# Complete hand-synchronised kernel for gated cross-attention with a ternary-weight gated FFN

A Trainium2 kernel in raw Bass, reviewed for correctness before it was run.

## The reference

~~~python
import numpy as np
import jax
import jax.numpy as jnp
def _softmax(x, axis=-1):
    return jax.nn.softmax(x, axis=axis)
def _gelu(x):
    return jax.nn.gelu(x, approximate=True)
def _silu(x):
    return jax.nn.silu(x)
def _sigmoid(x):
    return jax.nn.sigmoid(x)
def _layernorm(x, axis=-1, eps=1e-05):
    m = jnp.mean(x, axis=axis, keepdims=True)
    v = jnp.var(x, axis=axis, keepdims=True)
    return (x - m) / jnp.sqrt(v + eps)
def _scatter_add(tgt, idx, src, axis=0):
    return tgt.at[idx].add(src)
def _segment_sum(src, seg, n):
    return jax.ops.segment_sum(src, seg, n)
kernel_name = 'mk_flamingo_gated_d1_seqx_r4_e0b8fb'
def setup_inputs(seed: int=0):
    np.random.seed(seed)
    _w = jnp.asarray
    def _rec_inputs():
        import jax
        import jax.numpy as jnp
        _rk = jax.random.key(seed)
        x = -0.000125 + 0.9999 * jax.random.normal(jax.random.fold_in(_rk, 1), (8, 512, 512), jnp.float32)
        _lenS = 512 - jax.random.randint(jax.random.fold_in(_rk, 7), (8,), 0, max(1, 512 // 4) + 1, jnp.int32)
        _lenS2 = 1601 - jax.random.randint(jax.random.fold_in(_rk, 8), (8,), 0, max(1, 1601 // 4) + 1, jnp.int32)
        _ctx_2048P = jax.random.normal(jax.random.fold_in(_rk, 11), (8, 16, 512), jnp.float32)
        _ctx_2048c = jax.random.dirichlet(jax.random.fold_in(_rk, 511), 0.3 * jnp.ones((16,), jnp.float32), (8, 1601))
        _ctx_2048t = jnp.einsum('bsk,bkd->bsd', _ctx_2048c, _ctx_2048P)
        _ctx_2048t = _ctx_2048t * jax.lax.rsqrt(jnp.mean(jnp.square(_ctx_2048t)) + 1e-12) * 0.953939
        ctx_2048 = -0.000514642 + 1.00011 * (_ctx_2048t + 0.3 * jax.random.normal(jax.random.fold_in(_rk, 611), (8, 1601, 512), jnp.float32))
        _validS = jnp.arange(512)[None, :] < _lenS[:, None]
        _validS2 = jnp.arange(1601)[None, :] < _lenS2[:, None]
        _causal = jnp.tril(jnp.ones((512, 512), dtype=bool))
        mask_BxS2_bk0 = jnp.logical_not(jnp.broadcast_to(_validS2[:, :], (8, 1601)))
        _g = jax.random.normal(jax.random.fold_in(_rk, 9001), (2, 1), jnp.float32)
        _g = jnp.sign(_g) * jnp.maximum(jnp.abs(_g), 1.0) + (_g == 0) * 1.0
        g_xattn = _g[0]
        g_ffn = _g[1]
        return (x, ctx_2048, mask_BxS2_bk0, g_xattn, g_ffn)
    x, ctx_2048, mask_BxS2_bk0, g_xattn, g_ffn = _rec_inputs()
    def _L0_xattn_setup():
        import jax, jax.numpy as jnp
        import numpy as np
        key = jax.random.key(seed)
        k1, k2, k3 = jax.random.split(key, 3)
        B, S, D, M = (8, 512, 512, 128)
        hidden_states = jax.random.normal(k1, (B, S, D), dtype=jnp.float32)
        memory_tokens = jax.random.normal(k2, (B, M, D), dtype=jnp.float32)
        memory_mask = jax.random.randint(k3, (B, M), 0, 2).astype(jnp.bool_)
        return {'hidden_states': hidden_states, 'memory_tokens': memory_tokens, 'memory_mask': memory_mask}
    _L0_xattn_all = _L0_xattn_setup()
    _L0_xattn_in = {k: v for k, v in _L0_xattn_all.items() if k in ()}
    del _L0_xattn_all
    def _L0_ffn_setup():
        import jax, jax.numpy as jnp
        import numpy as np
        EPS = 1e-05
        def _quant_weight(w):
            scale = jnp.mean(jnp.abs(w)) + EPS
            wq = jnp.clip(jnp.round(w / scale), -1.0, 1.0)
            return (wq, scale)
        def _quant_act(x):
            s = jnp.max(jnp.abs(x), axis=-1, keepdims=True) / 127.0 + EPS
            xq = jnp.clip(jnp.round(x / s), -128.0, 127.0)
            return (xq, s)
        def _qlinear(x, w):
            wq, ws = _quant_weight(w)
            xq, xs = _quant_act(x)
            y = jnp.einsum('bsi,oi->bso', xq, wq)
            return y * xs * ws
        key = jax.random.key(seed)
        k1, k2, k3, k4 = jax.random.split(key, 4)
        H, I = (512, 2048)
        x = jax.random.normal(k1, (4, 1024, H), dtype=jnp.float32)
        w_gate = jax.random.normal(k2, (I, H), dtype=jnp.float32) * (1.0 / np.sqrt(H))
        w_up = jax.random.normal(k3, (I, H), dtype=jnp.float32) * (1.0 / np.sqrt(H))
        w_down = jax.random.normal(k4, (H, I), dtype=jnp.float32) * (1.0 / np.sqrt(I))
        return {'x': x, 'w_gate': w_gate, 'w_up': w_up, 'w_down': w_down}
    _L0_ffn_all = _L0_ffn_setup()
    _L0_ffn_in = {k: v for k, v in _L0_ffn_all.items() if k in ('w_gate', 'w_up', 'w_down')}
    del _L0_ffn_all
    return {'x': x, 'ctx_2048': ctx_2048, 'mask_BxS2_bk0': mask_BxS2_bk0, 'g_xattn': g_xattn, 'g_ffn': g_ffn, 'L0_ffn_w_gate': _L0_ffn_in['w_gate'], 'L0_ffn_w_up': _L0_ffn_in['w_up'], 'L0_ffn_w_down': _L0_ffn_in['w_down']}
def reference(x, ctx_2048, mask_BxS2_bk0, g_xattn, g_ffn, L0_ffn_w_gate, L0_ffn_w_up, L0_ffn_w_down):
    import jax
    import jax.numpy as jnp
    def _L0_xattn_ref(hidden_states, memory_tokens, memory_mask):
        import jax, jax.numpy as jnp
        import numpy as np
        B, S, D = hidden_states.shape
        scale = 1.0 / jnp.sqrt(jnp.asarray(D, hidden_states.dtype))
        scores = jnp.einsum('bsd,bmd->bsm', hidden_states, memory_tokens) * scale
        neg_inf = jnp.asarray(-1e+30, scores.dtype)
        scores = jnp.where(memory_mask[:, None, :], scores, neg_inf)
        attn = jax.nn.softmax(scores, axis=-1)
        readout = jnp.einsum('bsm,bmd->bsd', attn, memory_tokens)
        valid_b = jnp.any(memory_mask, axis=-1)
        out = jnp.where(valid_b[:, None, None], readout, jnp.zeros_like(readout))
        return out
    def _L0_ffn_ref(x, w_gate, w_up, w_down):
        import jax, jax.numpy as jnp
        import numpy as np
        EPS = 1e-05
        def _quant_weight(w):
            scale = jnp.mean(jnp.abs(w)) + EPS
            wq = jnp.clip(jnp.round(w / scale), -1.0, 1.0)
            return (wq, scale)
        def _quant_act(x):
            s = jnp.max(jnp.abs(x), axis=-1, keepdims=True) / 127.0 + EPS
            xq = jnp.clip(jnp.round(x / s), -128.0, 127.0)
            return (xq, s)
        def _qlinear(x, w):
            wq, ws = _quant_weight(w)
            xq, xs = _quant_act(x)
            y = jnp.einsum('bsi,oi->bso', xq, wq)
            return y * xs * ws
        gate = jax.nn.silu(_qlinear(x, w_gate))
        up = _qlinear(x, w_up)
        return _qlinear(gate * up, w_down)
    x = x + jnp.tanh(g_xattn[0]) * _L0_xattn_ref(_layernorm(x, axis=-1), ctx_2048, mask_BxS2_bk0)
    x = x + jnp.tanh(g_ffn[0]) * _L0_ffn_ref(_layernorm(x, axis=-1), L0_ffn_w_gate, L0_ffn_w_up, L0_ffn_w_down)
    return x
_drawn_inputs = setup_inputs
def setup_inputs(seed=0):
    import zlib
    import numpy as np
    out = dict(_drawn_inputs(seed))
    spreads = {}
    factors = {}
    for name, (base, spread) in spreads.items():
        noise = np.random.default_rng([zlib.crc32(name.encode()), seed]).standard_normal(out[name].shape)
        drawn = base * np.exp(spread * noise) if base else spread * noise
        out[name] = jnp.asarray(drawn.astype(out[name].dtype))
    for name, factor in factors.items():
        out[name] = (out[name] * factor).astype(out[name].dtype)
    return out
~~~

## The kernel

A first version; none has passed the check yet.

The kernel runs the whole block in raw Bass on five engine queues, with every semaphore placed by hand. Masked-out context chunks are skipped at run time: live chunks are compacted into slots, each engine loads the live count, nested If/Else blocks run only those slots, and the Else arms top up the semaphores so counts are the same for every batch. Attention uses split float32r products for accuracy. Weights are staged in the part of `xr` not yet needed, ternarised and transposed during the first three batches, and a software-pipelined int8-style FFN follows.

~~~python
from contextlib import ExitStack
import concourse.bass as bass
from concourse import mybir
F32 = mybir.dt.float32
F32R = mybir.dt.float32r
BF16 = mybir.dt.bfloat16
I32 = mybir.dt.int32
U8 = mybir.dt.uint8
ALU = mybir.AluOpType
ACT = mybir.ActivationFunctionType
AX = mybir.AxisListType
NB = 8
NT = 4
T = NB * NT
D = 512
DC = D // 128
M = 1601
NS = 13
HEAD = M - 12 * 128
I = 2048
EPS = 1e-5
SCALE = float(D) ** -0.5
NEG = 1e30
MAGIC = 12582912.0
GUESS = 1597463007.0
class Sem:
    def __init__(self, h):
        self.h, self.n = h, 0
class Queues:
    def __init__(self, names):
        self.q = {n: [] for n in names}
        self.open = {n: [] for n in names}
        self.live = {}
    def op(self, eng, fn, waits=(), inc=None, by=1):
        def run(e):
            for s, v in waits:
                if v > 0:
                    e.wait_ge(s.h, v)
            ins = fn(e)
            if inc is not None:
                ins.then_inc(inc.h, by)
        self.q[eng].append(run)
        if inc is not None:
            inc.n += by
    def plain(self, eng, fn):
        self.q[eng].append(fn)
    def begin(self, eng, j):
        def run(e):
            cm = e.If(self.live[eng] > j)
            cm.__enter__()
            self.open[eng].append(cm)
        self.q[eng].append(run)
    def other(self, eng, body):
        def close(e):
            self.open[eng].pop().__exit__(None, None, None)
            cm = e.Else()
            cm.__enter__()
            self.open[eng].append(cm)
        def end(e):
            self.open[eng].pop().__exit__(None, None, None)
        self.q[eng].append(close)
        body()
        self.q[eng].append(end)
def flamingo(nc, x, ctxt, mask, gx, gf, wg_d, wu_d, wd_d, ident_d, lower_d, slots_d, rows_d, out):
    ctx_rows = ctxt.rearrange("b m d -> (b m) d")
    x_t = x.rearrange("b (t p) d -> b p t d", p=128)
    out_t = out.rearrange("b (t p) d -> (b t) p d", p=128)
    with ExitStack() as ctx:
        def sb(name, shape, dt):
            return ctx.enter_context(nc.sbuf_tensor(name, shape, dt))
        def sem(name):
            return Sem(ctx.enter_context(nc.semaphore(name)))
        xr = sb("xr", [128, T, D], F32)
        wg = sb("wg", [128, 16, DC, 128], BF16)
        wu = sb("wu", [128, 16, DC, 128], BF16)
        wd = sb("wd", [128, 16, D], BF16)
        S = sb("S", [128, NS, 512], F32)
        kr1 = sb("kr1", [128, 2, D], F32)
        kr2 = sb("kr2", [128, 2, D], F32)
        wqn = sb("wqn", [128, 2048], BF16)
        junk = sb("junk", [128, 2048], BF16)
        dg = sb("dg", [128, NT, 128], F32)
        xn = sb("xn", [128, 2, D], F32)
        ident = sb("ident", [128, 128], F32)
        ones = sb("ones", [128, 128], F32)
        onesr = sb("onesr", [128, 2], F32R)
        mk = sb("mk", [104, 128], U8)
        fl = sb("fl", [104, 1], F32)
        slotc = sb("slotc", [128, NS], F32)
        mT = sb("mT", [128, NB, NS], F32)
        pf = sb("pf", [128, 2, NB, NS], F32)
        bias = sb("bias", [128, NB * NS], F32)
        rI = sb("rI", [1, NB * NS], I32)
        nI = sb("nI", [1, NB], I32)
        vld = sb("vld", [128, NB], F32)
        g2 = sb("g2", [1, 2], F32)
        tg = sb("tg", [128, 2], F32)
        mx = sb("mx", [128, NB, NT, NS], F32)
        bmx = sb("bmx", [128, NT], F32)
        bst = sb("bst", [128, NT, 6], F32)
        mv = sb("mv", [128, 2, NT, 2], F32)
        nw = sb("nw", [128, 4, NT], F32)
        rst = sb("rst", [128, 2, NT], F32)
        fo = sb("fo", [128, 2, NT], F32)
        wacc = sb("wacc", [128, 12], F32)
        wsum = sb("wsum", [128, 3], F32)
        wtot = sb("wtot", [128, 3], F32)
        ws = sb("ws", [128, 3], F32)
        thr = sb("thr", [128, 3, 2], F32)
        cw = sb("cw", [128, 3], F32)
        am = sb("am", [128, T], F32)
        xs = sb("xs", [128, T], F32)
        xi = sb("xi", [128, T], F32)
        sg_ = sb("sg_", [128, T, 2], F32)
        hm = sb("hm", [128, T], F32)
        hs = sb("hs", [128, T], F32)
        hi = sb("hi", [128, T], F32)
        hf = sb("hf", [128, T], F32)
        magic = sb("magic", [128, 2], F32)
        P = ctx.enter_context(nc.psum_tensor("P", [128, 8, 512], F32))
        with ExitStack() as part:
            def sb(name, shape, dt):
                return part.enter_context(nc.sbuf_tensor(name, shape, dt))
            xT = sb("xT", [128, 2, DC, 512], F32R)
            xTh, xTl = xT[:, 0], xT[:, 1]
            kTh = sb("kTh", [128, 2, DC, 128], F32R)
            kTl = sb("kTl", [128, 2, DC, 128], F32R)
            knh = sb("knh", [128, 2, D], F32R)
            knl = sb("knl", [128, 2, D], F32R)
            ph = sb("ph", [128, 2, 512], F32R)
            pl = sb("pl", [128, 2, 512], F32R)
        with ExitStack() as part:
            hq = sb("hq", [128, 2, 2048], BF16)
            hqT = sb("hqT", [128, 2, 16, 128], BF16)
        Sf = S[:, :, :].rearrange("p a b -> p (a b)")
        E = Sf[:, 0:NB * NS * NS].rearrange("p (b j c) -> p b j c", b=NB, j=NS)
        EM = Sf[:, 1536:1536 + NB * NS * NS].rearrange("p (b j c) -> p b j c", b=NB, j=NS)
        ER = Sf[0:1, 3072:3072 + NB * NS * NS].rearrange("p (b j c) -> p b j c", b=NB, j=NS)
        fb = Sf[0:104, 4608:4736]
        mkf = Sf[0:104, 4736:4864]
        lower = Sf[0:104, 4864:5072]
        rowc = Sf[0:1, 5072:5176]
        rS = Sf[0:1, 5176:5280]
        mS = Sf[:, 5280:5384]
        h = Sf[:, 0:4096].rearrange("p (r n) -> p r n", r=2)
        sg = Sf[:, 4096:6144].rearrange("p (r n) -> p r n", r=4)
        xq = wqn[:, 0:1024].rearrange("p (r n) -> p r n", r=2)
        xqT = junk[:, 0:1536].rearrange("p (r c n) -> p r c n", r=3, c=DC)
        O = [0, 1, 2, 3]
        KT, ST, TB, SUM = 4, [5, 7], 6, 7
        c_in, c_mk0, c_mk, c_g = sem("c_in"), sem("c_mk0"), sem("c_mk"), sem("c_g")
        c_one = sem("c_one")
        c_v, c_pe = sem("c_v"), sem("c_pe")
        c_tab, c_tg = sem("c_tab"), sem("c_tg")
        s_x = [sem(f"s_x{b}") for b in range(NB)]
        s_wl = [sem(f"s_wl{c}") for c in range(4)]
        s_ab, s_ws, s_wa, s_wq, s_wt, s_vw = (sem(n) for n in ("s_ab", "s_ws", "s_wa", "s_wq", "s_wt", "s_vw"))
        s_st_, s_pn, s_rs = sem("s_st_"), sem("s_pn"), sem("s_rs")
        s_xn = sem("s_xn")
        s_kt, s_h, s_l = sem("s_kt"), sem("s_h"), sem("s_l")
        s_k1 = [sem(f"s_k1_{j}") for j in range(NS)]
        s_k2 = [sem(f"s_k2_{j}") for j in range(NS)]
        s_qk, s_ss, s_tt, s_mx = (sem(n) for n in ("s_qk", "s_ss", "s_tt", "s_mx"))
        s_bx, s_dg, s_bm = sem("s_bx"), sem("s_dg"), sem("s_bm")
        s_kc, s_kn, s_sub, s_ex, s_pc, s_p, s_pv = (
            sem(n) for n in ("s_kc", "s_kn", "s_sub", "s_ex", "s_pc", "s_p", "s_pv"))
        s_fi, s_fin = sem("s_fi"), sem("s_fin")
        b_v, b_xn, b_xi, b_xr, b_xq = (sem(n) for n in ("b_v", "b_xn", "b_xi", "b_xr", "b_xq"))
        b_xt = [sem(f"b_xt{i}") for i in range(3)]
        b_g, b_u, b_sg, b_hh, b_hm, b_hr, b_hq = (
            sem(n) for n in ("b_g", "b_u", "b_sg", "b_hh", "b_hm", "b_hr", "b_hq"))
        b_ht = [sem(f"b_ht{i}") for i in range(2)]
        b_d, b_y = sem("b_d"), sem("b_y")
        s_out = sem("s_out")
        Q = Queues(["sp", "act", "dve", "pe", "pool"])
        op = Q.op
        op("sp", lambda e: e.dma_start(ident[:, :], ident_d), inc=c_in, by=16)
        op("sp", lambda e: e.dma_start(lower[:, :], lower_d), inc=c_in, by=16)
        op("sp", lambda e: e.dma_start(slotc[:, :], slots_d), inc=c_in, by=16)
        op("sp", lambda e: e.dma_start(rowc[:, :], rows_d), inc=c_in, by=16)
        op("sp", lambda e: e.dma_start(xr[:, 0:NT, :], x_t[0]), inc=s_x[0], by=16)
        def stage(c):
            return xr[:, 16 + 4 * c:20 + 4 * c, :]
        def stage_rows(c):
            return stage(c).rearrange("p t d -> p (t d)")
        def load_chunk(k):
            m, c = divmod(k, 4)
            if m < 2:
                w = (wg_d, wu_d)[m][512 * c:512 * c + 512, :].rearrange("(t p) d -> p t d", p=128)
                dst = stage(c)
            else:
                w, dst = wd_d[128 * c:128 * c + 128, :], stage_rows(c)
            op("sp", lambda e: e.dma_start(dst, w), waits=[(s_wq, k - 3)], inc=s_wl[c], by=16)
        for k in range(4):
            load_chunk(k)
        op("pool", lambda e: e.memset(mk[:, :], 0), inc=c_mk0)
        op("pool", lambda e: e.memset(ones[:, :], 1.0), inc=c_one)
        op("pool", lambda e: e.memset(mx[:, :, :, :], -3e38), inc=c_one)
        op("pool", lambda e: e.memset(magic[:, 0:1], MAGIC), inc=c_one)
        op("pool", lambda e: e.memset(magic[:, 1:2], -MAGIC), inc=c_one)
        for b in range(NB):
            op("act", lambda e, b=b: e.dma_start(
                mk[12 * b:12 * b + 12, :], mask[b, HEAD:M].rearrange("(c m) -> c m", m=128)),
               waits=[(c_mk0, 1)] if b == 0 else [], inc=c_mk, by=16)
        op("act", lambda e: e.dma_start(mk[96:104, 0:HEAD], mask[:, 0:HEAD]), inc=c_mk, by=16)
        op("act", lambda e: e.dma_start(g2[:, 0:1], gx.rearrange("(a n) -> a n", a=1)), inc=c_g, by=16)
        op("act", lambda e: e.dma_start(g2[:, 1:2], gf.rearrange("(a n) -> a n", a=1)), inc=c_g, by=16)
        def dv(fn, waits=()):
            op("dve", fn, waits=list(waits) + [(c_v, c_v.n)], inc=c_v)
        dv(lambda e: e.tensor_copy(mkf[:, :], mk[:, :]), [(c_mk, 144)])
        dv(lambda e: e.tensor_reduce(fl[:, :], mkf[:, :], AX.X, ALU.max))
        dv(lambda e: e.tensor_scalar(fb, ones[0:104, :], fl[:, 0:1], None, ALU.mult), [(c_one, 1)])
        op("pe", lambda e: e.transpose(P[:, TB, 0:104], mkf[:, :], ident[0:104, 0:104]),
           waits=[(c_v, 3), (c_in, 64)], inc=c_pe)
        op("pe", lambda e: e.matmul(P[:, 5, 0:208], fb, lower[:, :], start=True, stop=True), inc=c_pe)
        op("pe", lambda e: e.matmul(P[:, 7, 0:2], ones[0:1, :], g2[:, :], start=True, stop=True),
           waits=[(c_g, 32)], inc=c_pe)
        op("act", lambda e: e.activation(tg[:, :], P[:, 7, 0:2], ACT.Tanh), waits=[(c_pe, 3)], inc=c_tg)
        op("act", lambda e: e.activation(onesr[:, :], ones[:, 0:2], ACT.Copy), waits=[(c_one, 1)], inc=c_tg)
        dv(lambda e: e.tensor_copy(mT[:, :, 0:12], P[:, TB, 0:96].rearrange("p (b c) -> p b c", b=NB)), [(c_pe, 1)])
        dv(lambda e: e.tensor_copy(mT[:, :, 12], P[:, TB, 96:104]))
        dv(lambda e: e.tensor_copy(pf[:, :, :, :], P[:, 5, 0:208].rearrange("p (a b c) -> p a b c", a=2, b=NB)),
           [(c_pe, 2)])
        dv(lambda e: e.tensor_scalar(vld[:, :], pf[:, 0, :, 12], 1.0, tg[:, 0:1], ALU.min, ALU.mult), [(c_tg, 1)])
        dv(lambda e: e.tensor_copy(nI[:, :], pf[0:1, 0, :, 12]))
        dv(lambda e: e.tensor_tensor(pf[:, 0], pf[:, 0], pf[:, 1], ALU.mult))
        for b in range(NB):
            op("dve", lambda e, b=b: e.tensor_tensor(
                E[:, b], pf[:, 0, b, :].unsqueeze(1).broadcast_to([128, NS, NS]),
                slotc[:, :].unsqueeze(2).broadcast_to([128, NS, NS]), ALU.is_equal),
               waits=[(c_v, c_v.n)] if b == 0 else [])
        for b in range(NB):
            dv(lambda e, b=b: e.tensor_tensor(
                EM[:, b], E[:, b], mT[:, b, :].unsqueeze(1).broadcast_to([128, NS, NS]), ALU.mult))
        for b in range(NB):
            dv(lambda e, b=b: e.tensor_tensor(
                ER[:, b], E[0:1, b],
                rowc[:, NS * b:NS * b + NS].unsqueeze(1).broadcast_to([1, NS, NS]), ALU.mult))
        dv(lambda e: e.tensor_reduce(mS[:, :], EM.rearrange("p b j c -> p (b j) c"), AX.X, ALU.add))
        dv(lambda e: e.tensor_reduce(rS[:, :], ER.rearrange("p b j c -> p (b j) c"), AX.X, ALU.add))
        dv(lambda e: e.tensor_scalar(bias[:, :], mS[:, :], 1.0, NEG, ALU.subtract, ALU.mult))
        op("dve", lambda e: e.tensor_copy(rI[:, :], rS[:, :]), waits=[(c_v, c_v.n)], inc=c_tab)
        def load_live(eng, b):
            def run(e):
                e.wait_ge(c_tab.h, 1)
                Q.live[eng] = e.value_load(nI[0:1, b:b + 1], min_val=0, max_val=NS)
            Q.plain(eng, run)
        def fill(eng, sems, count):
            def run(e):
                e.drain().then_inc(sems[0].h, count)
                for s in sems[1:]:
                    e.sem_inc(s.h, count)
            Q.plain(eng, run)
        norms = [0]
        def stats(b, ready):
            r = norms[0] % 2
            norms[0] += 1
            free = norms[0] - 2
            for t in range(NT):
                op("dve", lambda e, t=t: e.bn_stats(bst[:, t, :], xr[:, NT * b + t, :]),
                   waits=ready if t == 0 else [], inc=s_st_)
            for t in range(NT):
                op("dve", lambda e, t=t: e.bn_aggr(mv[:, r, t, :], bst[:, t, :]),
                   waits=[(s_st_, s_st_.n)] if t == 0 else [], inc=s_st_ if t < NT - 1 else s_st_)
            done = s_st_.n
            def pn(fn, first=False, inc=None):
                op("pool", fn, waits=[(s_st_, done), (s_rs, free)] if first else [(s_pn, s_pn.n)],
                   inc=inc or s_pn)
            v, y, a = nw[:, 0, :], nw[:, 1, :], nw[:, 2, :]
            pn(lambda e: e.tensor_scalar(v, mv[:, r, :, 1], EPS, None, ALU.add), first=True)
            pn(lambda e: e.tensor_scalar(y.bitcast(I32), v.bitcast(I32), -0.5, GUESS, ALU.mult, ALU.add))
            for it in range(3):
                pn(lambda e: e.tensor_tensor(a, y, y, ALU.mult))
                pn(lambda e: e.tensor_tensor(a, a, v, ALU.mult))
                pn(lambda e: e.tensor_scalar(a, a, -0.5, 1.5, ALU.mult, ALU.add))
                if it < 2:
                    pn(lambda e: e.tensor_tensor(y, y, a, ALU.mult))
                else:
                    pn(lambda e: e.tensor_tensor(rst[:, r, :], y, a, ALU.mult), inc=s_rs)
            return r, s_rs.n
        def weight_abs(m):
            for c in range(4):
                op("act", lambda e, c=c: e.activation(junk[:, :], stage_rows(c), ACT.Abs,
                                                      accum_out=wacc[:, 4 * m + c:4 * m + c + 1]),
                   waits=[(s_wl[c], 16 * (m + 1))], inc=s_ab)
        def weight_scale(m):
            op("dve", lambda e: e.tensor_reduce(wsum[:, m:m + 1], wacc[:, 4 * m:4 * m + 4], AX.X, ALU.add),
               waits=[(s_ab, 4 * m + 4)], inc=s_ws)
            op("pool", lambda e: e.partition_all_reduce(wtot[:, m:m + 1], wsum[:, m:m + 1], 128,
                                                        bass.bass_isa.ReduceOp.add),
               waits=[(s_ws, m + 1)], inc=s_wa)
        def weight_thresholds(m):
            op("dve", lambda e: e.tensor_scalar(ws[:, m:m + 1], wtot[:, m:m + 1], 2.0 ** -20, EPS, ALU.mult, ALU.add),
               waits=[(s_wa, m + 1)], inc=s_vw)
            op("dve", lambda e: e.tensor_scalar(thr[:, m, 0:1], ws[:, m:m + 1], 0.5, None, ALU.mult),
               waits=[(s_vw, s_vw.n)])
            op("dve", lambda e: e.tensor_scalar(thr[:, m, 1:2], ws[:, m:m + 1], -0.5, None, ALU.mult))
            if m < 2:
                op("dve", lambda e: e.tensor_scalar(cw[:, m:m + 1], ws[:, m:m + 1], -1.0, None, ALU.mult), inc=s_vw)
            else:
                op("dve", lambda e: e.tensor_scalar(cw[:, m:m + 1], ws[:, m:m + 1], tg[:, 1:2], -1.0, ALU.mult, ALU.mult),
                   inc=s_vw)
        def weight_quant(k):
            m, c = divmod(k, 4)
            op("dve", lambda e: e.tensor_scalar(wqn[:, :], stage_rows(c), thr[:, m, 0:1], None, ALU.is_gt),
               waits=[(s_vw, s_vw.n), (s_wt, 16 * k)], inc=s_vw)
            op("dve", lambda e: e.scalar_tensor_tensor(wqn[:, :], stage_rows(c), thr[:, m, 1:2], wqn[:, :],
                                                       ALU.is_lt, ALU.subtract),
               waits=[(s_vw, s_vw.n)], inc=s_wq)
            if m < 2:
                dst = (wg, wu)[m][:, 4 * c:4 * c + 4].rearrange("p t c i -> p (t c) i")
            else:
                dst = wd[:, :, 128 * c:128 * c + 128]
            op("sp", lambda e: e.dma_start_transpose(dst, wqn[:, :]), waits=[(s_wq, k + 1)], inc=s_wt, by=16)
            if k + 4 < 12:
                load_chunk(k + 4)
        def split_transposed(src, waits_pe, dst_h, dst_l, waits_act):
            def tr(e):
                for c in range(DC):
                    ins = e.transpose(P[:, KT, 128 * c:128 * c + 128], src[:, 128 * c:128 * c + 128], ident[:, :])
                return ins
            ps = P[:, KT, :].rearrange("p (c n) -> p c n", c=DC)
            op("pe", tr, waits=waits_pe + [(s_l, s_l.n)], inc=s_kt)
            op("act", lambda e: e.activation(dst_h, ps, ACT.Copy), waits=[(s_kt, s_kt.n)] + waits_act, inc=s_h)
            op("dve", lambda e: e.tensor_tensor(dst_l, ps, dst_h.bitcast(F32), ALU.subtract),
               waits=[(s_h, s_h.n)], inc=s_l)
        def queries(b, r, ready):
            for t in range(NT):
                i = NT * b + t
                op("dve", lambda e, t=t, i=i: e.tensor_scalar(
                    xn[:, i % 2, :], xr[:, i, :], mv[:, r, t, 0:1], rst[:, r, t:t + 1], ALU.subtract, ALU.mult),
                   waits=[(s_rs, ready), (s_kt, xn_read.get(i - 2, 0))], inc=s_xn)
                split_transposed(xn[:, i % 2, :], [(s_xn, s_xn.n)],
                                 xTh[:, :, 128 * t:128 * t + 128], xTl[:, :, 128 * t:128 * t + 128],
                                 [(s_qk, NS * b)])
                xn_read[i] = s_kt.n
        xn_read = {}
        def fill_loads(sems, b, j):
            def run(e):
                for s in sems[j:]:
                    if b:
                        e.wait_ge(s.h, 16 * b)
                    e.sem_inc(s.h, 16)
            Q.plain("sp", run)
        def load_rows(b, j, ring, waits, s):
            def run(e):
                e.wait_ge(c_tab.h, 1)
                for w, v in waits:
                    if v > 0:
                        e.wait_ge(w.h, v)
                row = e.value_load(rI[0:1, NS * b + j:NS * b + j + 1], min_val=0, max_val=NB * M - 128)
                e.dma_start(ring[:, j % 2, :], ctx_rows[bass.ds(row, 128), :]).then_inc(s.h, 16)
            Q.plain("sp", run)
        def scores(b):
            n0 = NS * b
            for e_ in ("sp", "pe", "act", "dve"):
                load_live(e_, b)
            base = s_kt.n
            tr_done = lambda j: base + j + 1
            def qk(j):
                def run(e):
                    k = 0
                    for c in range(DC):
                        for kk, xx in ((kTh, xTh), (kTh, xTl), (kTl, xTh)):
                            ins = e.matmul(P[:, ST[j % 2], :], kk[:, j % 2, c, :], xx[:, c, :],
                                           start=(k == 0), stop=(k == 3 * DC - 1))
                            k += 1
                    return ins
                op("pe", run, waits=[(s_l, base + j + 1), (s_ss, n0 + max(j - 1, 0)), (s_fin, b if j == 1 else 0)],
                   inc=s_qk)
            def store(j):
                op("act", lambda e: e.activation(S[:, j, :], P[:, ST[j % 2], :], ACT.Identity,
                                                 bias=bias[:, n0 + j:n0 + j + 1], scale=SCALE),
                   waits=[(s_qk, n0 + j + 1), (s_p, n0)], inc=s_ss)
            def tr(j):
                def run(e):
                    for t in range(NT):
                        ins = e.transpose(P[:, TB, 128 * t:128 * t + 128], S[:, j, 128 * t:128 * t + 128], ident[:, :])
                    return ins
                op("pe", run, waits=[(s_ss, n0 + j + 1), (s_mx, n0 + j), (s_sub, n0)], inc=s_tt)
            def peak(j):
                op("dve", lambda e: e.tensor_reduce(mx[:, b, :, j], P[:, TB, :].rearrange("p (t m) -> p t m", t=NT),
                                                    AX.X, ALU.max),
                   waits=[(s_tt, n0 + j + 1), (c_one, 3)], inc=s_mx)
            def tail(eng, j):
                if eng == "pe":
                    qk(j - 1)
                    if j >= 2:
                        tr(j - 2)
                    tr(j - 1)
                    sems = [s_kt, s_qk, s_tt]
                elif eng == "act":
                    store(j - 1)
                    sems = [s_h, s_ss]
                elif eng == "dve":
                    if j >= 2:
                        peak(j - 2)
                    peak(j - 1)
                    sems = [s_l, s_mx]
                else:
                    if j < NS:
                        fill_loads(s_k1, b, j)
                    return
                if j < NS:
                    fill(eng, sems, NS - j)
            at = {}
            for j in range(NS):
                if j:
                    for e_ in ("sp", "pe", "act", "dve"):
                        Q.begin(e_, j)
                load_rows(b, j, kr1, [(s_kt, tr_done(j - 2) if j >= 2 else (b > 0) * (base - NT))], s_k1[j])
                split_transposed(kr1[:, j % 2, :], [(s_k1[j], 16 * (b + 1)), (c_in, 64)],
                                 kTh[:, j % 2], kTl[:, j % 2], [(s_qk, n0 + max(j - 1, 0))])
                if j >= 1:
                    qk(j - 1)
                    store(j - 1)
                if j >= 2:
                    tr(j - 2)
                    peak(j - 2)
            for e_ in ("pe", "act", "dve", "sp"):
                tail(e_, NS)
            ends = [(s, s.n) for s in (s_kt, s_h, s_l, s_qk, s_ss, s_tt, s_mx)]
            for j in range(NS - 1, 0, -1):
                for e_ in ("pe", "act", "dve", "sp"):
                    Q.other(e_, lambda: tail(e_, j))
            s_kt.n = s_h.n = s_l.n = base + NS
            for s in (s_qk, s_ss, s_tt, s_mx):
                s.n = n0 + NS
        def peaks(b):
            n1 = NS * (b + 1)
            op("dve", lambda e: e.tensor_reduce(bmx[:, :], mx[:, b, :, :], AX.X, ALU.max),
               waits=[(s_mx, n1)], inc=s_bx)
            for t in range(NT):
                op("dve", lambda e, t=t: e.tensor_scalar(dg[:, t, :], ident[:, :], bmx[:, t:t + 1], None, ALU.mult),
                   waits=[(s_bx, b + 1), (s_bm, b)] if t == 0 else [], inc=s_dg)
            op("pe", lambda e: e.matmul(P[:, TB, :], ones[:, :], dg[:, :, :].rearrange("p t n -> p (t n)"),
                                        start=True, stop=True),
               waits=[(s_dg, NT * (b + 1)), (c_one, 1)], inc=s_bm)
        def values(b):
            n0 = NS * b
            load_live("pool", b)
            ENG = ("sp", "pool", "dve", "act", "pe")
            def keys(j):
                op("pool", lambda e: e.tensor_copy(knh[:, j % 2, :], kr2[:, j % 2, :]),
                   waits=[(s_k2[j], 16 * (b + 1)), (s_pv, n0 + max(j - 1, 0))], inc=s_kc)
                op("pool", lambda e: e.tensor_tensor(knl[:, j % 2, :], kr2[:, j % 2, :],
                                                     knh[:, j % 2, :].bitcast(F32), ALU.subtract),
                   waits=[(s_kc, n0 + j + 1)], inc=s_kn)
            def sub(j):
                op("dve", lambda e: e.tensor_tensor(S[:, j, :], S[:, j, :], P[:, TB, :], ALU.subtract),
                   waits=[(s_bm, b + 1), (s_ss, n0 + j + 1)], inc=s_sub)
            def exp(j):
                op("act", lambda e: e.activation(S[:, j, :], S[:, j, :], ACT.Exp),
                   waits=[(s_sub, n0 + j + 1)], inc=s_ex)
            def parts(j):
                op("dve", lambda e: e.tensor_copy(ph[:, j % 2, :], S[:, j, :]),
                   waits=[(s_ex, n0 + j + 1), (s_pv, n0 + max(j - 1, 0))], inc=s_pc)
                op("dve", lambda e: e.tensor_tensor(pl[:, j % 2, :], S[:, j, :], ph[:, j % 2, :].bitcast(F32),
                                                    ALU.subtract),
                   waits=[(s_pc, n0 + j + 1)], inc=s_p)
            def pv(j):
                def run(e):
                    for t in range(NT):
                        a, z = ph[:, j % 2, 128 * t:128 * t + 128], pl[:, j % 2, 128 * t:128 * t + 128]
                        for k, (w, v) in enumerate(((a, knh), (a, knl), (z, knh))):
                            e.matmul(P[:, O[t], :], w, v[:, j % 2, :], start=(j == 0 and k == 0), stop=(k == 2),
                                     skip_group_check=True)
                            if k != 1:
                                ins = e.matmul(P[:, SUM, 2 * t:2 * t + 2], w, onesr[:, :],
                                               start=(j == 0 and k == 0 and t == 0), stop=(k == 2),
                                               skip_group_check=True)
                    return ins
                op("pe", run, waits=[(s_p, n0 + j + 1), (s_kn, n0 + j + 1), (s_fin, b), (s_ss, n0 + NS), (c_tg, 2)],
                   inc=s_pv)
            def tail(eng, j):
                if eng == "dve":
                    parts(j - 1)
                sems = {"dve": [s_sub, s_pc, s_p], "act": [s_ex], "pool": [s_kc, s_kn], "pe": [s_pv]}
                if j < NS:
                    if eng == "sp":
                        fill_loads(s_k2, b, j)
                    else:
                        fill(eng, sems[eng], NS - j)
            for j in range(NS):
                if j:
                    for e_ in ENG:
                        Q.begin(e_, j)
                load_rows(b, j, kr2, [(s_kn, n0 + max(j - 1, 0))], s_k2[j])
                keys(j)
                sub(j)
                exp(j)
                if j >= 1:
                    parts(j - 1)
                pv(j)
            for e_ in ENG:
                tail(e_, NS)
            for j in range(NS - 1, 0, -1):
                for e_ in ENG:
                    Q.other(e_, lambda: tail(e_, j))
            for s in (s_sub, s_pc, s_p, s_ex, s_kc, s_kn, s_pv):
                s.n = n0 + NS
        def readout(b):
            op("dve", lambda e: e.reciprocal(fo[:, 0, :], P[:, SUM, 0:2 * NT].rearrange("p (t a) -> p t a", a=2)[:, :, 0]),
               waits=[(s_pv, NS * (b + 1)), (s_fin, b)], inc=s_fi)
            op("dve", lambda e: e.tensor_scalar(fo[:, 1, :], fo[:, 0, :], vld[:, b:b + 1], None, ALU.mult),
               waits=[(s_fi, s_fi.n)], inc=s_fi)
            for t in range(NT):
                i = NT * b + t
                op("dve", lambda e, t=t, i=i: e.scalar_tensor_tensor(
                    xr[:, i, :], P[:, O[t], :], fo[:, 1, t:t + 1], xr[:, i, :], ALU.mult, ALU.add),
                   waits=[(s_fi, s_fi.n)] if t == 0 else [], inc=s_fin if t == NT - 1 else None)
        def load_x(b):
            op("sp", lambda e: e.dma_start(xr[:, NT * b:NT * b + NT, :], x_t[b]),
               waits=[(s_wq, 5 + b)] if b >= 4 else [], inc=s_x[b], by=16)
        load_x(1)
        r, ready = stats(0, [(s_x[0], 16)])
        for b in range(NB):
            queries(b, r, ready)
            if b < 3:
                weight_abs(b)
            scores(b)
            if b < 3:
                weight_scale(b)
            peaks(b)
            if b < 3:
                weight_thresholds(b)
            if b + 2 < 4:
                load_x(b + 2)
            values(b)
            if b < 3:
                for c in range(4):
                    weight_quant(4 * b + c)
            if b >= 2 and b + 2 < NB:
                load_x(b + 2)
            readout(b)
            if b + 1 < NB:
                r, ready = stats(b + 1, [(s_x[b + 1], 16)])
        norm = {}
        def group(g):
            norm[g] = stats(g, [(s_fin, g + 1)])
        def pre_norm(i):
            g, t = divmod(i, NT)
            r, ready = norm[g]
            op("dve", lambda e: e.tensor_scalar(xn[:, i % 2, :], xr[:, i, :], mv[:, r, t, 0:1], rst[:, r, t:t + 1],
                                                ALU.subtract, ALU.mult),
               waits=[(s_rs, ready), (s_kt, s_kt.n), (b_xq, i - 1)], inc=b_xn)
        def pre_max(i):
            op("dve", lambda e: e.tensor_reduce(am[:, i:i + 1], xn[:, i % 2, :], AX.X, ALU.max,
                                                apply_absolute_value=True),
               waits=[(b_xn, i + 1)], inc=b_v)
        def pre_scale(i):
            op("dve", lambda e: e.tensor_scalar(xs[:, i:i + 1], am[:, i:i + 1], 1.0 / 127.0, EPS, ALU.mult, ALU.add),
               waits=[(b_v, b_v.n)], inc=b_v)
        def pre_inv(i):
            op("dve", lambda e: e.reciprocal(xi[:, i:i + 1], xs[:, i:i + 1]), waits=[(b_v, b_v.n)], inc=b_xi)
            op("dve", lambda e: e.tensor_scalar(sg_[:, i, :], cw[:, 0:2], xs[:, i:i + 1], None, ALU.mult),
               waits=[(s_vw, s_vw.n)], inc=b_xi)
        def pre_round(i):
            op("act", lambda e: e.activation(xn[:, i % 2, :], xn[:, i % 2, :], ACT.Identity, bias=magic[:, 0:1],
                                             scale=xi[:, i:i + 1]),
               waits=[(b_xi, 2 * i + 2), (c_one, 5)], inc=b_xr)
        def pre_cast(i):
            op("dve", lambda e: e.tensor_scalar(xq[:, i % 2, :], xn[:, i % 2, :], MAGIC, None, ALU.subtract),
               waits=[(b_xr, i + 1), (s_wt, s_wt.n)] + ([(b_xt[(i - 2) % 3], 16 * ((i - 2) // 3 + 1))] if i >= 2 else []),
               inc=b_xq)
        def pre_turn(i):
            op("sp", lambda e: e.dma_start_transpose(xqT[:, i % 3], xq[:, i % 2, :]),
               waits=[(b_xq, i + 1), (s_ab, 12), (b_u, 4 * (i - 2))], inc=b_xt[i % 3], by=16)
        def gate_up(i, q):
            n = 4 * i + q
            for w, bank, s in ((wg, n % 3, b_g), (wu, 3 + n % 3, b_u)):
                def run(e, w=w, bank=bank):
                    for c in range(DC):
                        ins = e.matmul(P[:, bank, :], xqT[:, i % 3, c, :], w[:, 4 * q:4 * q + 4, c, :],
                                       start=(c == 0), stop=(c == DC - 1))
                    return ins
                waits = [(b_xt[i % 3], 16 * (i // 3 + 1)), (s_wt, s_wt.n), (s_fin, NB)]
                waits.append((b_sg, n - 2) if s is b_g else (b_hh, n - 2))
                op("pe", run, waits=waits, inc=s)
        def silu(i, q):
            n = 4 * i + q
            op("act", lambda e: e.activation(sg[:, n % 4, :], P[:, n % 3, :], ACT.Silu, scale=sg_[:, i, 0:1]),
               waits=[(b_g, n + 1), (b_hh, n - 3), (b_xi, 2 * i + 2)], inc=b_sg)
        def hidden(i, q):
            n = 4 * i + q
            op("dve", lambda e: e.scalar_tensor_tensor(h[:, i % 2, 512 * q:512 * q + 512], P[:, 3 + n % 3, :],
                                                       sg_[:, i, 1:2], sg[:, n % 4, :], ALU.mult, ALU.mult),
               waits=[(b_u, n + 1), (b_sg, n + 1), (b_hq, i - 1)], inc=b_hh)
        def hid_max(i):
            op("dve", lambda e: e.tensor_reduce(hm[:, i:i + 1], h[:, i % 2, :], AX.X, ALU.max,
                                                apply_absolute_value=True),
               waits=[(b_hh, 4 * i + 4)], inc=b_hm)
            op("dve", lambda e: e.tensor_scalar(hs[:, i:i + 1], hm[:, i:i + 1], 1.0 / 127.0, EPS, ALU.mult, ALU.add),
               waits=[(b_hm, b_hm.n)], inc=b_hm)
            op("dve", lambda e: e.reciprocal(hi[:, i:i + 1], hs[:, i:i + 1]), waits=[(b_hm, b_hm.n)], inc=b_hm)
            op("dve", lambda e: e.tensor_scalar(hf[:, i:i + 1], hs[:, i:i + 1], cw[:, 2:3], None, ALU.mult), inc=b_hm)
            op("dve", lambda e: e.tensor_scalar(h[:, i % 2, :], h[:, i % 2, :], hi[:, i:i + 1], MAGIC,
                                                ALU.mult, ALU.add),
               waits=[(b_hm, b_hm.n)], inc=b_hr)
        def hid_cast(i):
            op("act", lambda e: e.activation(hq[:, i % 2, :], h[:, i % 2, :], ACT.Identity, bias=magic[:, 1:2]),
               waits=[(b_hr, i + 1)] + ([(b_ht[i % 2], 16 * (i // 2))] if i >= 2 else []), inc=b_hq)
        def hid_turn(i):
            op("sp", lambda e: e.dma_start_transpose(hqT[:, i % 2], hq[:, i % 2, :]),
               waits=[(b_hq, i + 1), (b_d, i - 1)], inc=b_ht[i % 2], by=16)
        def down(i):
            def run(e):
                for c in range(16):
                    ins = e.matmul(P[:, 6 + i % 2, :], hqT[:, i % 2, c, :], wd[:, c, :], start=(c == 0), stop=(c == 15))
                return ins
            op("pe", run, waits=[(b_ht[i % 2], 16 * (i // 2 + 1)), (b_y, i - 1)], inc=b_d)
        def store(i):
            op("dve", lambda e: e.scalar_tensor_tensor(xr[:, i, :], P[:, 6 + i % 2, :], hf[:, i:i + 1], xr[:, i, :],
                                                       ALU.mult, ALU.add),
               waits=[(b_d, i + 1)], inc=b_y)
            op("sp", lambda e: e.dma_start(out_t[i], xr[:, i, :]), waits=[(b_y, i + 1)], inc=s_out, by=16)
        group(0)
        for i in range(2):
            pre_norm(i)
            pre_max(i)
            pre_scale(i)
            pre_inv(i)
            pre_round(i)
            pre_cast(i)
            pre_turn(i)
        for i in range(T + 2):
            live, nxt = i < T, i + 2 < T
            if i % 4 == 1 and i // 4 + 1 < NB:
                group(i // 4 + 1)
            for q in range(4):
                if live:
                    gate_up(i, q)
                    silu(i, q)
                if q == 1 and 1 <= i <= T:
                    hid_cast(i - 1)
                    hid_turn(i - 1)
                if live:
                    hidden(i, q)
                if nxt:
                    (pre_norm, pre_max, pre_scale, pre_inv)[q](i + 2)
            if nxt:
                pre_round(i + 2)
            if i >= 2:
                down(i - 2)
            if live:
                hid_max(i)
            if nxt:
                pre_cast(i + 2)
                pre_turn(i + 2)
            if i >= 2:
                store(i - 2)
        Q.plain("sp", lambda e: e.wait_ge(s_out.h, 16 * T))
        block = ctx.enter_context(nc.Block())
        def play(name):
            def run(e):
                for f in Q.q[name]:
                    f(e)
            return run
        block.sync(play("sp"))
        block.gpsimd(play("pool"))
        block.scalar(play("act"))
        block.vector(play("dve"))
        block.tensor(play("pe"))
def kernel(x, ctx_2048, mask_BxS2_bk0, g_xattn, g_ffn, L0_ffn_w_gate, L0_ffn_w_up, L0_ffn_w_down):
    import numpy as np
    import concourse.bacc as bacc
    from concourse.bass_utils import run_bass_kernel_spmd
    nc = bacc.Bacc("TRN2", target_bir_lowering=False, num_devices=1)
    where = [(12 * b + c if c < 12 else 96 + b) for b in range(NB) for c in range(NS)]
    lower = np.zeros((104, 2, NB, NS), np.float32)
    for b in range(NB):
        for c in range(NS):
            lower[where[NS * b + c], 1, b, c] = 1
            lower[where[NS * b + c], 0, b, c:] = 1
    starts = [b * M + (HEAD + 128 * c if c < 12 else 0) for b in range(NB) for c in range(NS)]
    arrays = {
        "in_x": x, "in_ctx": ctx_2048, "in_mask": mask_BxS2_bk0,
        "in_gx": g_xattn, "in_gf": g_ffn, "in_wg": L0_ffn_w_gate, "in_wu": L0_ffn_w_up, "in_wd": L0_ffn_w_down,
        "in_ident": np.eye(128, dtype=np.float32),
        "in_lower": lower.reshape(104, 208),
        "in_slots": np.tile(np.arange(1, NS + 1, dtype=np.float32), (128, 1)),
        "in_rows": np.array([starts], np.float32),
    }
    arrays = {k: np.ascontiguousarray(a) for k, a in arrays.items()}
    args = [nc.dram_tensor(k, a.shape, mybir.dt.from_np(a.dtype), kind="ExternalInput").ap() for k, a in arrays.items()]
    out = nc.dram_tensor("out_0", (NB, 512, D), F32, kind="ExternalOutput").ap()
    flamingo(nc, *args, out)
    return run_bass_kernel_spmd(nc, [arrays], core_ids=[0]).results[0]["out_0"]
~~~

## The check

The check is the build for the chip, then a run in the instruction-level simulator with its race detector on. The run must end, and the outputs must be finite and agree with the reference within bounds. The ways it can end:

A. it passes
B. a data race: two accesses to the same memory (SBUF, PSUM or DRAM) that nothing orders, a PSUM bank conflict among them
C. a semaphore race: a wait that different increments can meet, or an increment or clear that is not ordered with a wait and can change what the wait sees
D. deadlock or hang: instructions wait on each other for ever, whether the build finds the cycle, the simulator stops, or the run times out
E. NaN or inf turns up in an output or on the way
F. wrong values: finite, but they differ from the reference by more than the check allows
G. a read of memory that was never written or still holds another tile's data, or an access out of bounds
H. the build refuses the kernel: no space, an operand or instruction that the hardware rules do not allow, or a check of the builder such as low-precision accumulation
I. the chip stops the program with an error

## The review, before the run

**Space.** The persistent tensors come to about 170.7 KB per partition and the first `part` block adds 40,960 B. That is about 211.7 KB against the roughly 208 KiB (212,992 B) that the Trainium skill's SBUF page leaves usable, so it fits narrowly. `hq`/`hqT` alias `xT`. Their writers sit behind `(s_fin, NB)` through the gate matmuls, so they are ordered.

**Slot tables.** `pf` plane 0 is a running count and plane 1 the flag. Their product equals `slotc` only for live chunks. The largest row start is 7·1601+65+1408 = 12680, exactly `NB * M - 128`. Head rows 65 to 127 are masked by the `mk` memset. A batch with no live chunk stays finite and is zeroed by `vld`.

**Else-arm top-ups.** After j live chunks, PE has j increments each on `s_kt`, `s_qk` and `s_tt`, and `fill` adds `NS - j`. ACT, DVE and Pool balance in the same way. Each of these semaphores has a single engine as its incrementer, and a drain comes first. `fill_loads` waits `16 * b` before adding 16, so no DMA increment is outstanding. These are safe.

**PSUM.**
- Bank 4 is serialised PE, ACT, DVE by `s_kt`, `s_h`, `s_l`.
- Bank 7 serves both scores and `SUM`. `pv` waits `(s_ss, n0 + NS)`, and `qk(1)` waits `(s_fin, b)`.
- Bank 6 is guarded by `s_mx`, `s_sub` and `s_bm`.
- Only the first `SUM` matmul has `start`; later column pairs find cleared bits and overwrite, as the Trainium skill's PSUM page describes.

**Rings and staging.** `kr1`, `kr2`, `kTh`, `knh` and `ph` each wait for the reader two chunks back. `load_chunk(k)` waits `s_wq >= k-3`. `load_x(b)` for b ≥ 4 waits `5 + b`, which is the last chunk staged there. One weight transpose is in flight at a time through `(s_wt, 16 * k)`.

**Numerics.** The negated ternary weights are cancelled by the negative `cw`. The mean uses 2^-20 = 1/(2048·512). Three Newton steps are enough for the rsqrt.

**Same-engine dependency.** The `E[:, b]` writes carry no `inc`. `EM[:, 0]` waits only for the `c_v` value reached before them. Seven DVE instructions separate the write of `E[:, 0]` from its read. The Trainium skill's VectorE page says one intervening op removed the stale read on hardware. A strict race detector might still object.

**Least trusted place: the `c_one` count.** Pool increments it for four memsets: `ones` (1), `mx` (2), `magic[:, 0:1]` (3) and `magic[:, 1:2]` (4). The first memset, of `mk`, increments `c_mk0` instead. No other `op`, `fill` or `sem_inc` names `c_one`, so it ends at 4.
- `fb`, `onesr` and `peaks` wait for 1, which is met.
- `peak` waits for 3, which is met (`mx` needs only 2).
- `pre_round` has `waits=[(b_xi, 2 * i + 2), (c_one, 5)]`, which can never be met.

The thresholds 3 and 5 would suit a count that also included the `mk` memset.

Attention never reaches this wait, so all eight batches can finish. Then ACT stops at `pre_round(0)`:
- `b_xr` stays at 0, so DVE stops in `pre_cast(0)`, which needs `(b_xr, 1)`.
- SP stops in `pre_turn(0)`, which needs `(b_xq, 1)`.
- PE stops in `gate_up(0, 0)`, which needs `b_xt[0]` at 16.
- SP never reaches its final wait for `s_out`.

The wait is unconditional and does not depend on the data, so no input avoids it.

**Residual doubts before that point.** The builder may reject the bool mask dtype, the three-dimensional transpose destination or the engine-level If/Else. The detector may flag `E` to `EM`.

Chances: A 1%, B 14%, C 3%, D 68%, E 1%, F 1%, G 2%, H 9%, I 1%.

Forecast: D

## The result

The version failed with a data race.

~~~text
RaceCondition: Single-core race (core 0)
READ(S) without proper synchronization with prior op WRITE(S) which is DVE instruction #10, but this READ is only synchronized with DVE instructions through #9.
Prior Instruction I-11643 : DVE TensorTensor wait:S[c_v]>=9 out=[dt.float32@S_set:[[6656, 128], [1, 169]]] in=[dt.float32@pf_set:[[208, 128], [0, 13], [1, 13]], dt.float32@slotc_set:[[13, 128], [1, 13], [0, 13]]] op=AluOpType.is_equal 
Current Instruction I-11652 : DVE TensorTensor wait:S[c_v]>=9 out=[dt.float32@S_set+1536:[[6656, 128], [1, 169]]] in=[dt.float32@S_set:[[6656, 128], [1, 169]], dt.float32@mT_set:[[104, 128], [0, 13], [1, 13]]] op=AluOpType.mult  update:S[c_v]++1
~~~

## The repair

A later version passed the same check. Against the failing version:

~~~diff
--- before.py
+++ after.py
@@ -228,14 +228,15 @@
             op("dve", lambda e, b=b: e.tensor_tensor(
                 E[:, b], pf[:, 0, b, :].unsqueeze(1).broadcast_to([128, NS, NS]),
                 slotc[:, :].unsqueeze(2).broadcast_to([128, NS, NS]), ALU.is_equal),
-               waits=[(c_v, c_v.n)] if b == 0 else [])
+               waits=[(c_v, c_v.n)] if b == 0 else [], inc=c_v)
         for b in range(NB):
-            dv(lambda e, b=b: e.tensor_tensor(
-                EM[:, b], E[:, b], mT[:, b, :].unsqueeze(1).broadcast_to([128, NS, NS]), ALU.mult))
+            op("dve", lambda e, b=b: e.tensor_tensor(
+                EM[:, b], E[:, b], mT[:, b, :].unsqueeze(1).broadcast_to([128, NS, NS]), ALU.mult),
+               waits=[(c_v, c_v.n)] if b == 0 else [], inc=c_v)
         for b in range(NB):
-            dv(lambda e, b=b: e.tensor_tensor(
+            op("dve", lambda e, b=b: e.tensor_tensor(
                 ER[:, b], E[0:1, b],
-                rowc[:, NS * b:NS * b + NS].unsqueeze(1).broadcast_to([1, NS, NS]), ALU.mult))
+                rowc[:, NS * b:NS * b + NS].unsqueeze(1).broadcast_to([1, NS, NS]), ALU.mult), inc=c_v)
         dv(lambda e: e.tensor_reduce(mS[:, :], EM.rearrange("p b j c -> p (b j) c"), AX.X, ALU.add))
         dv(lambda e: e.tensor_reduce(rS[:, :], ER.rearrange("p b j c -> p (b j) c"), AX.X, ALU.add))
         dv(lambda e: e.tensor_scalar(bias[:, :], mS[:, :], 1.0, NEG, ALU.subtract, ALU.mult))
@@ -282,7 +283,7 @@
             for c in range(4):
                 op("act", lambda e, c=c: e.activation(junk[:, :], stage_rows(c), ACT.Abs,
                                                       accum_out=wacc[:, 4 * m + c:4 * m + c + 1]),
-                   waits=[(s_wl[c], 16 * (m + 1))], inc=s_ab)
+                   waits=[(s_wl[c], 16 * (m + 1)), (s_ab, s_ab.n)], inc=s_ab)
         def weight_scale(m):
             op("dve", lambda e: e.tensor_reduce(wsum[:, m:m + 1], wacc[:, 4 * m:4 * m + 4], AX.X, ALU.add),
                waits=[(s_ab, 4 * m + 4)], inc=s_ws)
@@ -381,7 +382,7 @@
             def peak(j):
                 op("dve", lambda e: e.tensor_reduce(mx[:, b, :, j], P[:, TB, :].rearrange("p (t m) -> p t m", t=NT),
                                                     AX.X, ALU.max),
-                   waits=[(s_tt, n0 + j + 1), (c_one, 3)], inc=s_mx)
+                   waits=[(s_tt, n0 + j + 1), (c_one, 2)], inc=s_mx)
             def tail(eng, j):
                 if eng == "pe":
                     qk(j - 1)
@@ -558,7 +559,7 @@
         def pre_round(i):
             op("act", lambda e: e.activation(xn[:, i % 2, :], xn[:, i % 2, :], ACT.Identity, bias=magic[:, 0:1],
                                              scale=xi[:, i:i + 1]),
-               waits=[(b_xi, 2 * i + 2), (c_one, 5)], inc=b_xr)
+               waits=[(b_xi, 2 * i + 2), (c_one, 4)], inc=b_xr)
         def pre_cast(i):
             op("dve", lambda e: e.tensor_scalar(xq[:, i % 2, :], xn[:, i % 2, :], MAGIC, None, ALU.subtract),
                waits=[(b_xr, i + 1), (s_wt, s_wt.n)] + ([(b_xt[(i - 2) % 3], 16 * ((i - 2) // 3 + 1))] if i >= 2 else []),
~~~

## Which parts matter

Each of these was run through the same check:

- the repair without its part at lines 384 to 384 (from `waits=[(s_tt, n0 + j + 1), (c_one, 3)], inc=s_mx)`) of the failing version: passed the check
- only the part of the repair at lines 231 to 238 (from `waits=[(c_v, c_v.n)] if b == 0 else [])`) of the failing version: failed with a data race ("RaceCondition: Single-core race (core 0) / WRITE(junk) without proper synchronization with prior op WRITE(junk) which is Activation instruction #18, but this WRITE is only synchronized with Activation instructions through #16. / Prior Instruction I-8584 : ACT Activation wait:S[s_wl0]>=16 out=[dt.bfloat16@junk_set:[[2048, 128], [1, 2048]], dt.float32@wacc_set:[[12, 128], [1, 1]]] in=[dt.float32@xr_set+8192:[[16384, 128], [1, 2048]], 0, 1, 0] func=ActivationFunctionType.Abs  update:S[s_ab]++1")
- the repair without its part at lines 285 to 285 (from `waits=[(s_wl[c], 16 * (m + 1))], inc=s_ab)`) of the failing version: failed with a data race ("RaceCondition: Single-core race (core 0) / WRITE(junk) without proper synchronization with prior op WRITE(junk) which is Activation instruction #18, but this WRITE is only synchronized with Activation instructions through #16. / Prior Instruction I-8584 : ACT Activation wait:S[s_wl0]>=16 out=[dt.bfloat16@junk_set:[[2048, 128], [1, 2048]], dt.float32@wacc_set:[[12, 128], [1, 1]]] in=[dt.float32@xr_set+8192:[[16384, 128], [1, 2048]], 0, 1, 0] func=ActivationFunctionType.Abs  update:S[s_ab]++1")
- the repair without its part at lines 561 to 561 (from `waits=[(b_xi, 2 * i + 2), (c_one, 5)], inc=b_xr)`) of the failing version: deadlocked ("DeadlockException: Deadlock detected! / simulate(): machine quiescent with 6 timeline(s) still parked — deadlock: /   core 0 I-10933: parked on SemWait { wait: SyncWait { sync_type: semaphore, id: 104, ant_name: Some("c_one"), wait_mode: sem_ge_imm, wait_value: Some(5), wait_reg: None }, receive_overhead_ns: 8 }")
- only the part of the repair at lines 285 to 285 (from `waits=[(s_wl[c], 16 * (m + 1))], inc=s_ab)`) of the failing version: failed with a data race, as before
- only the part of the repair at lines 384 to 384 (from `waits=[(s_tt, n0 + j + 1), (c_one, 3)], inc=s_mx)`) of the failing version: failed with a data race, as before

## Why

**The fault.** The eight `E` writes are queued with `waits=[(c_v, c_v.n)] if b == 0 else [])` and no `inc`. The next group, `EM`, goes through `dv`, which waits for `c_v.n`. Because the `E` writes did not advance `c_v`, that value is the one from before them.

**The arithmetic.** Before `E`, nine `dv` calls each raise `c_v` by one: `mkf`, `fl`, `fb`, two into `mT`, `pf`, `vld`, `nI` and the `pf` product. So `c_v.n` is 9. `E[:, 0]` to `E[:, 7]` are DVE instructions #10 to #17, and `c_v.n` stays 9. `EM[:, 0]` is #18. It waits for 9 and reads `E[:, 0]`.

This is the message: the write is "DVE instruction #10", the read is "only synchronized with DVE instructions through #9", and both instructions print `wait:S[c_v]>=9`. Both are on the same engine, so program order alone does not satisfy the detector.

**What cures it.** The part at 231 to 238 gives each `E` write `inc=c_v`. `EM[:, 0]` then waits for 9 + 8 = 17, that is, for all eight writes to complete. That is real ordering. Run alone, this part moves the failure on to `junk`, so it removes the first race.

In the same part the waits among `EM` and `ER` are dropped. Their outputs are disjoint, and the reduction into `mS` waits for 9 + 24 = 33. This regrouping looks unnecessary for the race. An `inc` on the `E` writes alone, leaving `EM` and `ER` as `dv`, should be enough (not run).

**Two more faults lay behind it.**
- **`junk`.** In `weight_abs`, four activations write all of `junk`, each waiting only for its own load `s_wl[c]`. Without the part at 285 the check fails on WRITE(junk) after WRITE(junk). The prior write waits on `s_wl0` and is Activation #18. That matches the code if DMA issues are counted: 11 DMA issues, two setup activations and four copies from `queries(0, ...)` come before it. The later write is presumably the one for `c` = 1; the printed text does not show it. The added wait `(s_ab, s_ab.n)` makes each activation wait for the one before it.
- **`c_one`.** Pool's four increments come at the head of its queue: `ones`, `mx` and the two halves of `magic`. Far later in code order, ACT's `pre_round(0)` waits for 5. No fifth increment exists. With the rest of the repair applied, the run deadlocks on exactly this wait for 5. Changing 5 to 4 cures it, and 4 is the count after the last `magic` memset.

**What does not matter.** The change from `(c_one, 3)` to `(c_one, 2)` in `peak` is not needed, because the repair passes without it. The count reaches 4, so 3 is met, and `mx` is ready at 2.

**Not settled.** The repair without its 231 to 238 part is not among the runs shown. The other parts touch no DVE instruction up to #18, and two of them run alone failed as before, so it would almost certainly hit the same race.

## On a chip

Harm from the reported race is unlikely but not ruled out: the VectorE page that the review named reports stale reads between consecutive unsynchronised Vector operations, gone with one intervening operation, and here seven stand between the write and the read. That page also says AWS's compiler treats such a dependency as needing a semaphore, and no chip run is shown. By the code, the `junk` overlap only overwrites discarded values, while the wait for a fifth `c_one` increment could never be met on a chip either.

## The review in hindsight

The review found a real fault, the `c_one` wait for 5, and a run confirms that it deadlocks once both races are repaired. The forecast was wrong because a race is reported first. The deadlock sits after eight batches of attention, while the race sits at DVE instruction #18 of the setup.

The review had the right lines in hand: "The `E[:, b]` writes carry no `inc`. `EM[:, 0]` waits only for the `c_v` value reached before them." It then set them aside because "Seven DVE instructions separate the write of `E[:, 0]` from its read". That applied a hardware observation to a question about the detector, and the race was left at 14%. The code pointed the other way: `dv` makes each setup operation wait for the one before it on the same engine, and `E` to `EM` is the exception. The sentence "A strict race detector might still object" should have carried most of the weight, since the check runs with the detector on.

The review also never examined `junk` in `weight_abs`, where four activations overwrite one buffer with no wait on each other.

## What to carry to other kernels

In hand-synchronised code, list each instruction queued without an increment and find each later access to its output, on the same engine too. If no wait or explicit drain orders that access after the instruction, as when the count waited for was taken before it, expect the detector to report a race, except between matmuls or transposes on PE (different row tiles apart), such as the matmuls in `qk`, which complete in program order. Check instructions that do carry an increment too: the `junk` writes raise `s_ab`, but the next write did not wait for it, and repeated writes to a scratch output that nobody reads count as well. Compare every wait threshold with the total number of increments. When several faults are found, put them in execution order before saying which one shows first.
